# A change to a kernel

A Trainium2 kernel in raw Bass. Each change is traced through the code before it is run; then its result is given, and at the end why.

## The inputs

From the reference program:

~~~python
kernel_name = 'mk_lm_tower_d1_tok_ids4096_r4_9bf0c8'
~~~

The reference program's inputs, by name, type and shape:

~~~text
x: int32 [4, 512]
L0_tok_A: float32 [16, 50257]
L0_tok_B: float32 [1024, 16]
L0_attn_Wqk_w: float32 [256, 1024]
L0_attn_Wqk_b: float32 [256]
L0_attn_Wv_w: float32 [128, 1024]
L0_attn_Wv_b: float32 [128]
L0_attn_Wo_w: float32 [1024, 128]
L0_attn_Wo_b: float32 [1024]
L0_ffn_gate_q: int32 [3584, 1024]
L0_ffn_gate_s: float32 [3584, 8]
L0_ffn_up_q: int32 [3584, 1024]
L0_ffn_up_s: float32 [3584, 8]
L0_ffn_down_q: int32 [1024, 3584]
L0_ffn_down_s: float32 [1024, 28]
~~~

## The kernel

This version passes the check below. Parts that the changes do not touch are left out, as marked.

~~~python
from contextlib import ExitStack
import concourse.bass as bass
from concourse import mybir
ALU = mybir.AluOpType
ACT = mybir.ActivationFunctionType
AX = mybir.AxisListType
F32 = mybir.dt.float32
F16 = mybir.dt.float16
BF16 = mybir.dt.bfloat16
I32 = mybir.dt.int32
P = 128
def lm_tower_kernel(nc, ids, A_T, B_T, wqkv_T, qkv_b, wo_T, wo_b, gu_q, gu_s, dn_q, dn_s, out):
    NT = ids.shape[1]
    R, D = B_T.shape
    HD = wo_T.shape[0]
    H = 8
    E = HD // H
    KD = D // P
    NB = 4
    TB = NT // NB
    S = TB * P
    IT = gu_q.shape[0]
    BI = 2
    NBLK = IT // BI
    HALF = D // 2
    EPS = 1e-5
# ... lines 27 to 33 stand in the diff
        def sb(name, shape, dt):
            return ctx.enter_context(nc.sbuf_tensor(name, shape, dt))
        def sem(name):
            return ctx.enter_context(nc.semaphore(name))
        hres = sb("hres", [P, NT, D], F32)
        xT = sb("xT", [P, NB, KD, 2, S], F16)
        wreg = sb("wreg", [P, 2, 2, BI, 2, D], F16)
        wgu, wdn = wreg[:, 0], wreg[:, 1]
        zT = sb("zT", [P, 2, BI, 2, S], F16)
        gsc = sb("gsc", [P, 2, BI, 2, KD], F32)
        qst = sb("qst", [P, 2, HALF], I32)
        sst = sb("sst", [P, 2, HALF], F32)
        sums = sb("sums", [P, 11 * S], F32)
        accd = sums[:, 0:2 * BI * S].rearrange("p (a b c) -> p a b c", a=BI, b=2)
        acca = sums[:, 2 * BI * S:4 * BI * S].rearrange("p (a b c) -> p a b c", a=BI, b=2)
        tmpa = sums[:, 4 * BI * S:(4 * BI + 2) * S].rearrange("p (b c) -> p b c", b=2)
        tnh = sums[:, (4 * BI + 2) * S:(4 * BI + 3) * S]
        oT = sb("oT", [P, 2, P], F32)
        identf = sb("identf", [P, P], F32)
        identb = sb("identb", [P, P], BF16)
        ids_sb = sb("ids_sb", [P, NT], I32)
        low = sb("low", [P, NT, R], F32)
        lowx = sb("lowx", [P, NT, R], F32)
        lres = sb("lres", [P, NT, R], F32)
        lpart = sb("lpart", [P, 2, NT, R], BF16)
        yl = sb("yl", [P, NT, R], F32)
        st1 = sb("st1", [P, TB, 2, 6], F32)
        mv1 = sb("mv1", [P, TB, 2], F32)
        rs1 = sb("rs1", [P, NT], F32)
        rs2 = sb("rs2", [P, TB], F32)
# ... lines 64 to 74 stand in the diff
        sall = sb("sall", [P, 4], F32)
        sexp = sb("sexp", [P, 8], I32)
        spow = sb("spow", [P, 8], I32)
        flat = wreg[:, :, :, :, :, :].rearrange("p w q a b c -> p (w q a b c)").bitcast(F32)
        wqkv = flat[:, 0:KD * 3 * HD].rearrange("p (k n) -> p k n", k=KD)
        BT = flat[0:R, 3072:4096]
        BcT = flat[0:R, 4096:5120]
        Bs = hres[:, NT - 1, 0:D // 2].bitcast(BF16)
# ... lines 83 to 106 stand in the diff
        brow = hres[0:1, NT - 8, 0:2 * MC].rearrange("p (j c) -> p j c", j=2)
        bparts = hres[0:1, NT - 9, :].bitcast(BF16)[:, 0:3 * MC].rearrange("p (j c) -> p j c", j=3)
        bo = hres[0:1, 0:2, :]
        boparts = hres[0:1, NT - 11:NT - 9, :].rearrange("p a c -> p (a c)").bitcast(BF16)[:, 0:3 * D]\
            .rearrange("p (j c) -> p j c", j=3)
        Bres = hres[0:R, NT - 4, :]
        Bparts = hres[0:R, NT - 6:NT - 4, :].rearrange("p a c -> p (a c)").bitcast(BF16)[:, 0:3 * D]\
            .rearrange("p (j c) -> p j c", j=3)
        Mf = hres[0:R, NT - 13, 0:MC]
        Mres = hres[0:R, NT - 13, MC:2 * MC]
        Mparts = hres[0:R, NT - 7, :].bitcast(BF16)[:, 0:3 * MC].rearrange("p (j c) -> p j c", j=3)
        gs_ld = hres[:, NT - 3, 0:NBLK * BI * 2 * KD]
        ds_ld = hres[0:IT, NT - 14, :]
        banks = ctx.enter_context(nc.psum_tensor("banks", [P, 8, 512], F32))
        def bank(i, n=1):
            return banks[:, i, :] if n == 1 else banks[:, i:i + n, :]
# ... lines 123 to 134 left out
        ones_set = sem("ones_set")
# ... lines 136 to 144 left out
        Bs_in = sem("Bs_in")
# ... lines 146 to 157 left out
        part1_made = sem("part1_made")
        res1_made = sem("res1_made")
        part2_made = sem("part2_made")
        part3_made = sem("part3_made")
        v_made = sem("v_made")
        stacks_made = sem("stacks_made")
        stackT_ps = sem("stackT_ps")
        qT_made = sem("qT_made")
        kT_made = sem("kT_made")
# ... lines 167 to 181 stand in the diff
        oT_made = sem("oT_made")
        wo_ps = sem("wo_ps")
        h_made = sem("h_made")
        st2_made = sem("st2_made")
# ... lines 186 to 209 left out
        def tiles(eng, slot, head, lag):
            turns = (NT - head) // TB
            for s in range(head):
                slot(s, s, 0)
            with eng.Fori(0, turns) as i:
                for r in range(head, head + TB):
                    slot(i * TB + r, r, i)
            for s in range(head + turns * TB, NT + lag):
                slot(s, s, 0)
# ... lines 219 to 234 stand in the diff
        for p_, o_ in enumerate(OWNER):
            i_ = OWNER[:p_].count(o_)
            GROUPS.append((o_, i_, i_ % 2, i_ // 2 + (0 if o_ == "D" else ND // 2)))
        RING = 4
        LAG = BI + 1
        PER_BLK = NB * BI
# ... lines 241 to 246 left out
        def evac_wait(eng, s, p):
            o, i, _, _ = GROUPS[p]
            eng.wait_ge(dve_evac if o == "D" else act_evac, s * (ND if o == "D" else NA) + i + 1)
        def schedule(eng, slot):
            for s in range(LAG + 1):
                slot(s, s, s // PER_BLK)
# ... lines 253 to 277 left out
        def stand(eng):
            eng.sem_inc(waited, 1)
        @block.sync
        def _(sp):
# ... lines 282 to 284 left out
            sp.dma_start(brow[:, 0, 0:3 * HD], qkv_b).then_inc(bias_in, 16)
# ... lines 286 to 291 left out
            for g, j in enumerate((0, 1, 2, 0, 1, 0)):
                sp.dma_start(Bs[g * R:(g + 1) * R, :], Bparts[:, j, :]).then_inc(Bs_in, 16)
# ... lines 294 to 296 left out
            for j in range(3):
                sp.dma_start(Ms[KS + j:KS + j + 1, :], bparts[:, j, :]).then_inc(Ms_in, 16)
            sp.wait_ge(boparts_made, 1)
            for j in range(3):
                sp.dma_start(Bs[KS + j:KS + j + 1, :], boparts[:, j, :]).then_inc(Bs_in, 16)
# ... lines 302 to 339 left out
            for t in range(NT):
                sp.wait_ge(down_added, 2 + (NBLK - 1) * NT + t + 1)
                sp.dma_start(out[t * P:(t + 1) * P, :], hres[:, t, :]).then_inc(out_done, 16)
            sp.wait_ge(out_done, 16 * NT)
        @block.gpsimd
        def _(pool):
            pool.memset(identf[:, :], 0.0).then_inc(ident_step, 1)
            pool.memset(identb[:, :], 0.0).then_inc(ident_step, 1)
            pool.wait_ge(ident_step, 2)
            for m in (identf, identb):
                pool.affine_select(out=m[:, :], in_=m[:, :], compare_op=ALU.not_equal, fill=1.0, base=0,
                                   pattern=[[-1, P]], channel_multiplier=1).then_inc(ident_step, 1)
            pool.wait_ge(ids_in, 16)
            for t in range(NT):
                pool.indirect_dma_start(out=low[:, t, :], out_offset=None, in_=A_T,
# ... lines 355 to 390 stand in the diff
                pool.tensor_tensor(w[:, 1, :], sst[:, d % 2, :], w[:, 0, :], ALU.subtract)\
                    .then_inc(wlo_made, 1)
            def slot(s, r, B):
                it, pit, pz = r % BI, (r - 1) % BI, (r - 1) // BI % 2
                def add(i):
                    m = i % 2
                    pool.wait_ge(act_evac, s * NA + i + 1)
                    if i >= 4:
                        pool.wait_ge(pool_added, s * (NA - 2) + i - 3)
                    pool.tensor_tensor(acca[:, it, m, :], acca[:, it, m, :], tmpa[:, m, :], ALU.add)\
                        .then_inc(pool_added, 1)
                if has_z(r):
                    for m in range(2):
                        pool.wait_ge(dve_evac, (s - 1) * ND + ND - 1 + m)
                        pool.wait_ge(pool_added, (s - 1) * (NA - 2) + NA - 3 + m)
                        pool.tensor_tensor(accd[:, pit, m, :], accd[:, pit, m, :], acca[:, pit, m, :],
                                           ALU.add).then_inc(merged, 1)
                if has_groups(r):
                    for i in range(2, 4):
                        add(i)
                if has_z(r):
                    pool.wait_ge(zhi_made, s)
                    pool.tensor_tensor(zT[:, pz, pit, 1, :], accd[:, pit, 1, :], zT[:, pz, pit, 0, :],
                                       ALU.subtract).then_inc(zlo_made, 1)
                if has_groups(r):
                    for i in range(4, NA):
                        add(i)
                for d in prefetch(r)[1]:
                    split_lo(B + 1, (r // PER_BLK + 1) % 2, d)
            def norm_slot(s, r, i):
                if tile_live(r, 2):
# ... lines 422 to 426 left out
                    pool.tensor_tensor(nmr2[:, t:t + 1], nmean2[:, t:t + 1], rs2[:, t:t + 1], ALU.mult)\
# ... lines 428 to 431 left out
            schedule(pool, slot)
        @block.scalar
        def _(act):
            act.wait_ge(BcT_ps, 1)
            act.activation(Bc[:, :, :].rearrange("p k r -> p (k r)"), bank(6)[:, 0:KD * R], ACT.Copy)\
                .then_inc(Bc_made, 1)
            for c, dst in enumerate((lowTs0, lowTs)):
                for a in range(2):
                    act.wait_ge(lstackT_ps, 2 * c + a + 1)
                    act.activation(dst[0:KX, a * 1024:(a + 1) * 1024], bankb(4 + a)[0:KX, :], ACT.Copy)\
                        .then_inc(lowTs_made, 1)
            def qkv_slot(s, r, i):
                p = r % 2
# ... lines 445 to 453 stand in the diff
                    act.activation(kT[0:KX, bass.ds(b * H, H), t * P:(t + 1) * P] if not isinstance(s, int) else
                                   kT[0:KX, b * H:(b + 1) * H, t * P:(t + 1) * P],
                                   bankb(5 + 2 * (1 - p))[0:KX, :].rearrange("p (h s) -> p h s", h=H), ACT.Copy)\
                        .then_inc(kT_made, 1)
                if tile_live(r, 0):
# ... lines 459 to 481 stand in the diff
            def split_hi(B, par, d):
                act.wait_ge(w_made, B * DN_UNITS + d + 1)
                act.activation(dn_unit(par, d)[:, 0, :], sst[:, d % 2, :], ACT.Copy).then_inc(whi_made, 1)
            def slot(s, r, B):
                it, pit, pz, par = r % BI, (r - 1) % BI, (r - 1) // BI % 2, r // PER_BLK % 2
                for p, (o, i, m, k) in enumerate(GROUPS):
                    if o == "D" or not has_groups(r):
                        continue
                    if i == 0 and r % PER_BLK == 0:
                        act.wait_ge(gsc_in[par], gsc_loads(s, r, B))
                    act.wait_ge(group_ps, s * (ND + NA) + p + 1)
                    if i < 2:
                        dst = acca[:, it, m, :]
                        if r >= BI:
                            act.wait_ge(merged, s * 2 - 3 + m)
                    else:
                        dst = tmpa[:, m, :]
                        if r >= 1 or i >= 4:
                            act.wait_ge(pool_added, s * (NA - 2) + i - 3)
                    act.activation(dst, bank(p % RING), ACT.Copy, scale=gsc[:, par, it, m, k:k + 1])\
                        .then_inc(act_evac, 1)
                    if i == 1:
                        tanh(s, r)
                    if i == 3:
                        z_hi(s, r)
                if not has_groups(r):
                    tanh(s, r)
                    z_hi(s, r)
                for k in prefetch(r)[0]:
                    cast_gu(B + 1, 1 - par, k)
                for d in prefetch(r)[1]:
                    split_hi(B + 1, 1 - par, d)
# ... lines 514 to 520 left out
            def z_hi(s, r):
                if has_z(r):
                    act.wait_ge(zf_made, s)
                    act.activation(zT[:, (r - 1) // BI % 2, (r - 1) % BI, 0, :], accd[:, (r - 1) % BI, 1, :],
                                   ACT.Copy).then_inc(zhi_made, 1)
            def norm_slot(s, r, i):
                if tile_live(r, 0):
# ... lines 528 to 530 left out
                    act.activation(oT[:, r % 2, :], bank(r % 2)[:, 0:HD], ACT.Copy).then_inc(oT_made, 1)
                if tile_live(r, 3):
                    t, b = (r - 3) % TB, i + (r - 3) // TB
                    for j in range(2):
                        act.wait_ge(xsT_ps, s * 2 - 5 + j)
                        act.activation(xT[:, b, 4 * j:4 * j + 4, 0, t * P:(t + 1) * P],
                                       bank(6 + j).rearrange("p (k s) -> p k s", k=4),
                                       ACT.Copy).then_inc(xhi_made, 1)
                if tile_live(r, 1):
                    act.wait_ge(st2_made, s)
                    stand(act)
                    act.activation(hres[:, i * TB + (r - 1), :].rearrange("p (a c) -> p a c", a=2),
                                   bank(2 + 2 * ((r - 1) % 2), 2), ACT.Copy).then_inc(h_made, 1)
                if tile_live(r, 2):
# ... lines 545 to 550 left out
                    act.activation(xs[:, r % 2, :], hres[:, n, :], ACT.Identity, scale=rs2[:, t:t + 1],
                                   bias=nmr2[:, t:t + 1]).then_inc(xs_made, 1)
                if 2 * r < GU_UNITS:
                    for k in (2 * r, 2 * r + 1):
# ... lines 555 to 562 stand in the diff
        def _(dve):
            done = [0]
            def link(ins):
                done[0] += 1
                ins.then_inc(chain, 1)
                dve.wait_ge(chain, done[0])
            def fill(stack, parts):
                last = None
                for j, (a, c) in enumerate(((0, 3), (3, 5), (5, 6))):
                    last = dve.tensor_copy(stack[:, :, a:c, :],
                                           parts(j).unsqueeze(2).broadcast_to([P, stack.shape[1], c - a, E]))
                return last
            dve.wait_ge(BT_in, 16)
            dve.tensor_reduce(bmean[:, :], BT, AX.X, ALU.add).then_inc(Bc_step, 1)
            dve.wait_ge(Bc_step, 1)
            dve.tensor_scalar(bmean[:, :], bmean[:, :], 1.0 / D, None, ALU.mult).then_inc(Bc_step, 1)
            dve.wait_ge(Bc_step, 2)
            dve.tensor_scalar(BcT, BT, bmean[:, 0:1], None, ALU.subtract).then_inc(Bc_step, 1)
# ... lines 581 to 607 left out
            dve.memset(lstack[:, :, KS:KX], 1.0).then_inc(ones_set, 1)
# ... lines 609 to 625 left out
            dve.tensor_scalar(sexp[:, 4:5], sexp[:, 2:3], -1, 265, ALU.mult, ALU.add).then_inc(spow_step, 1)
            dve.tensor_tensor(sexp[:, 6:7], sexp[:, 0:1], sexp[:, 1:2], ALU.add).then_inc(spow_step, 1)
            dve.wait_ge(spow_step, 4)
            dve.tensor_tensor(sexp[:, 7:8], sexp[:, 6:7], sexp[:, 2:3], ALU.add).then_inc(spow_step, 1)
            dve.tensor_scalar(sexp[:, 5:6], sexp[:, 6:7], -1, 347, ALU.mult, ALU.add).then_inc(spow_step, 1)
            dve.wait_ge(spow_step, 6)
            dve.tensor_scalar(sexp[:, 7:8], sexp[:, 7:8], -252, 1, ALU.add, ALU.max).then_inc(spow_step, 1)
# ... lines 633 to 639 left out
            link(dve.tensor_tensor(yl[:, :, :], bank(0)[:, 0:NT * R].rearrange("p (n r) -> p n r", n=NT),
                                   low[:, :, :], ALU.mult))
            link(dve.tensor_reduce(rs1[:, :], yl[:, :, :], AX.X, ALU.add))
            link(dve.tensor_scalar(rs1[:, :], rs1[:, :], 0.0, 4.0 / D, ALU.max, ALU.mult))
            dve.tensor_scalar(rs1[:, :], rs1[:, :], EPS, None, ALU.add).then_inc(var1_made, 1)
            dve.wait_ge(bo_in, 16)
            link(dve.tensor_copy(boparts[:, 0, :], bo[:, 0, :]))
            link(dve.tensor_tensor(bo[:, 1, :], bo[:, 0, :], boparts[:, 0, :], ALU.subtract))
            link(dve.tensor_copy(boparts[:, 1, :], bo[:, 1, :]))
            dve.tensor_tensor(boparts[:, 2, :], bo[:, 1, :], boparts[:, 1, :], ALU.subtract)\
# ... lines 650 to 652 left out
            link(dve.scalar_tensor_tensor(out=lowx[:, :, :], in0=low[:, :, :], scalar=2.0,
                                          in1=rs1[:, :].unsqueeze(2).broadcast_to([P, NT, R]),
                                          op0=ALU.mult, op1=ALU.mult))
            low_stack(lowx[:, :, :])
# ... lines 657 to 669 stand in the diff
                    stand(dve)
                    qs = qstack[:, p, :, 0:KS].rearrange("p h (r e) -> p h r e", r=TERMS)
                    ks = kstack[:, p, :, 0:KS].rearrange("p h (r e) -> p h r e", r=TERMS)
                    def pt(j, x):
                        return part[:, p, j, x * HD:(x + 1) * HD].rearrange("p (h e) -> p h e", h=H)
                    fill(qs, lambda j: pt(j, 0))
# ... lines 676 to 684 stand in the diff
                    dve.tensor_copy(qT[0:KS, bass.ds(b * H, H), t * P:(t + 1) * P] if not isinstance(s, int) else
                                    qT[0:KS, b * H:(b + 1) * H, t * P:(t + 1) * P],
# ... lines 687 to 734 stand in the diff
                        t, b = (r - 3) % TB, i + (r - 3) // TB
                        dve.wait_ge(xhi_made, s * 2 - 5 + j)
                        xd = xT[:, b, 4 * j:4 * j + 4, :, t * P:(t + 1) * P]
                        dve.tensor_tensor(xd[:, :, 1, :], bank(6 + j)
                                          .rearrange("p (k s) -> p k s", k=4), xd[:, :, 0, :], ALU.subtract)\
                            .then_inc(xlo_made, 1)
                if tile_live(r, 0):
                    if r >= 2:
                        dve.wait_ge(oT_ps, s - 1)
                    dve.tensor_copy(o_cur[:, r % 2, :], o_sb[:, r % TB, i + r // TB, :]).then_inc(ocur_made, 1)
                t = (r - 1) % TB
                if tile_live(r, 1):
                    dve.wait_ge(wo_ps, s)
                    stand(dve)
                    for j in range(2):
                        x = dve.bn_stats(st1[:, t, j, :], bank(2 + 2 * ((r - 1) % 2) + j))
# ... lines 751 to 757 left out
                if tile_live(r, 1):
                    dve.wait_ge(dve_step, s)
                    dve.tensor_scalar(nmean2[:, t:t + 1], mv1[:, t, 0:1], -1.0, None, ALU.mult)
                    dve.tensor_scalar(rs2[:, t:t + 1], mv1[:, t, 1:2], XS ** -2, EPS * XS ** -2, ALU.mult, ALU.add)\
                        .then_inc(var2_made, 1)
                for d in first_down_units(r):
                    dequant(0, 0, d)
            def dequant(B, par, d):
                dve.wait_ge(q_in[d % 2], B * (8 * UNITS) + 8 * GU_UNITS + (d // 2 + 1) * 16)
                dve.wait_ge(s_in[d % 2], B * (8 * DN_UNITS) + (d // 2 + 1) * 16)
# ... lines 768 to 774 stand in the diff
                t = (r - LAG) // BI % NB * TB + (r - LAG) % BI * 2
                hv = hres[:, t + 1 if count[1] else t, :].rearrange("p (a c) -> p a c", a=2)
                dve.wait_ge(down_ps, count[0])
                dve.scalar_tensor_tensor(out=hv, in0=bank(4 + 2 * count[1], 2), scalar=spow[:, 7:8].bitcast(F32),
                                         in1=hv, op0=ALU.mult, op1=ALU.add).then_inc(down_added, 1)
            def slot(s, r, B):
# ... lines 781 to 787 left out
                def z():
                    if has_z(r):
# ... lines 790 to 795 left out
                        dve.scalar_tensor_tensor(out=accd[:, pit, 1, :], in0=tnh[:, :],
                                                 scalar=spow[:, 5:6].bitcast(F32), in1=accd[:, pit, 1, :],
                                                 op0=ALU.mult, op1=ALU.mult).then_inc(zf_made, 1)
# ... lines 799 to 803 left out
                for p, (o, i, m, k) in enumerate(GROUPS):
# ... lines 805 to 810 left out
                    if i < 2:
                        if r >= BI:
                            dve.wait_ge(zlo_made, s - 1)
                        dve.tensor_scalar(acc, bank(p % RING), sc, None, ALU.mult).then_inc(dve_evac, 1)
                    else:
                        dve.wait_ge(dve_evac, s * ND + i - 1)
                        dve.scalar_tensor_tensor(out=acc, in0=bank(p % RING), scalar=sc, in1=acc,
                                                 op0=ALU.mult, op1=ALU.add).then_inc(dve_evac, 1)
# ... lines 819 to 828 left out
        def _(pe):
            pe.wait_ge(ident_step, 4)
            pe.wait_ge(Bc_step, 3)
            for k in range(KD):
                i = pe.transpose(bank(6)[:, k * R:(k + 1) * R], BcT[:, k * P:(k + 1) * P], identf[0:R, 0:R])
# ... lines 834 to 836 left out
            for k in range(KD):
                pe.matmul(bank(7)[0:R, 0:3 * HD], Bc[:, k, :], wqkv[:, k, :], start=(k == 0), stop=(k == KD - 1))
            for k in range(KD):
                i = pe.matmul(bank(7)[0:R, 3 * HD:MC], Bc[:, k, :], Bc[:, k, :], start=(k == 0),
                              stop=(k == KD - 1))
            i.then_inc(M_ps, 1)
            def transpose_low(count):
                pe.wait_ge(lstack_made, count)
                for n in range(NT):
                    i = pe.transpose(bankb(4 + n // 8)[0:KX, n % 8 * P:(n % 8 + 1) * P], lstack[:, n, :],
                                     identb[:, :])
# ... lines 848 to 854 stand in the diff
                i = pe.matmul(bank(0)[:, n * R:(n + 1) * R], lowTs0[0:KS, n * P:(n + 1) * P],
                              Ms[0:KS, 3 * HD:MC], start=True, stop=True)
            i.then_inc(y_ps, 1)
            transpose_low(2)
# ... lines 859 to 865 stand in the diff
                if tile_live(r, 2):
                    pe.wait_ge(stacks_made, s - 1)
                    if r >= 4:
                        pe.wait_ge(qT_made, s - 3)
                        pe.wait_ge(kT_made, s - 3)
                    for j, (st, rows) in enumerate(((qstack, KS), (kstack, KX))):
                        for h in range(H):
                            x = pe.transpose(bankb(4 + 2 * (r % 2) + j)[0:rows, h * P:(h + 1) * P],
                                             st[:, r % 2, h, 0:rows], identb[:, :])
                    x.then_inc(stackT_ps, 1)
            tiles(pe, qkv_slot, 4, 3)
# ... lines 877 to 924 stand in the diff
                    pe.wait_ge(oT_made, s)
                    if r >= 3:
                        pe.wait_ge(h_made, s - 2)
                    ns = bass.ds((i * TB + (r - 1)) * P, P)
                    for j in range(2):
                        pe.matmul(bank(2 + 2 * p + j), lowTs0[0:KX, ns], Bs[0:KX, j * 512:(j + 1) * 512],
                                  start=True, stop=False)
                        x = pe.matmul(bank(2 + 2 * p + j), oT[:, p, :], woT[:, j * 512:(j + 1) * 512],
                                      start=False, stop=True)
                    x.then_inc(wo_ps, 1)
                if tile_live(r, 0):
                    pe.wait_ge(ocur_made, s + 1)
                    pe.transpose(bank(r % 2)[:, 0:HD], o_cur[:, r % 2, :], identf[:, :]).then_inc(oT_ps, 1)
                if tile_live(r, 3):
                    p = (r - 3) % 2
                    pe.wait_ge(xs_made, s - 2)
                    for j in range(2):
                        if r >= 4:
                            pe.wait_ge(xlo_made, s * 2 - 7 + j)
                        for k in range(4):
                            x = pe.transpose(bank(6 + j)[:, k * P:(k + 1) * P],
# ... lines 946 to 952 stand in the diff
            def slot(s, r, B):
                it, c, par = r % BI, r // BI % NB, r // PER_BLK % 2
                downs = []
                if LAG <= r < SLOTS + LAG:
                    dr = r - LAG
                    zpar, dpar, t0 = dr // BI % 2, dr // PER_BLK % 2, dr % BI * 2
                    downs = [(t, k, zp, wp, j) for t in range(2) for k in range(BI)
                             for zp, wp in ((0, 0), (0, 1), (1, 0)) for j in range(2)]
                half = len(downs) // 2
                def down(x):
                    t, k, zp, wp, j = downs[x]
                    if x == 0 and dr % PER_BLK == 0:
                        pe.wait_ge(wlo_made, B * DN_UNITS + DN_UNITS)
                    if x == 0 and dr % BI == 0:
                        pe.wait_ge(zlo_made, s - 1)
                    if x % half == 0:
                        pe.wait_ge(down_added, (s - LAG) * 2 + t + 1)
                    i = pe.matmul(bank(4 + 2 * t + j), zT[:, zpar, k, zp, (t0 + t) * P:(t0 + t + 1) * P],
                                  wdn[:, dpar, k, wp, j * 512:(j + 1) * 512],
                                  start=(k == 0 and (zp, wp) == (0, 0)),
                                  stop=(k == BI - 1 and (zp, wp) == (1, 0)))
                    if x % half == half - 1:
                        i.then_inc(down_ps, 1)
                for p, (o, _, m, k) in enumerate(GROUPS):
                    n = len(GROUPS)
                    for x in range(len(downs) * max(p - 2, 0) // (n - 2), len(downs) * max(p - 1, 0) // (n - 2)):
                        down(x)
                    if not has_groups(r):
                        continue
                    if p == 0 and r % PER_BLK < BI:
                        pe.wait_ge(gu_cast, B * GU_UNITS + (it + 1) * 4)
                    if p >= RING:
                        evac_wait(pe, s, p - RING)
                    elif r >= 1:
                        evac_wait(pe, s - 1, n + p - RING)
                    w = wgu[:, par, it, m, k * P:(k + 1) * P]
                    pe.matmul(bank(p % RING), w, xT[:, c, k, 0, :], start=True, stop=False)
                    pe.matmul(bank(p % RING), w, xT[:, c, k, 1, :], start=False, stop=True)\
                        .then_inc(group_ps, 1)
            schedule(pe, slot)
def kernel(x, L0_tok_A, L0_tok_B, L0_attn_Wqk_w, L0_attn_Wqk_b, L0_attn_Wv_w, L0_attn_Wv_b, L0_attn_Wo_w,
# ... lines 994 to 1000 left out
    D = L0_tok_B.shape[0]
    HD = L0_attn_Wv_w.shape[0]
# ... lines 1003 to 1034 left out
~~~

## The check

Each version is built for the chip and then run in the instruction-level simulator with its race detector on. The run must end, and the outputs must be finite and agree with the reference within bounds. A version can fail by a data race, a semaphore race, a deadlock, NaN or inf, wrong values, a read of memory that it has not written, or a refusal by the build. The simulator fills memory that was never written with NaN and refuses most reads of bytes that still belong to an earlier tile.

## Change 1, to the kernel above

~~~diff
--- before.py
+++ after.py
@@ -27,7 +27,9 @@
     TERMS = 6
     KS = TERMS * E
     KX = KS + 3
-    EXP_UP = 10.39
+    KM = KS + 2
+    HG = 4
+    VC = 32
     XS = 1024.0
     ctx = ExitStack()
     with ctx:
@@ -64,11 +66,9 @@
         nmean2 = sb("nmean2", [P, TB], F32)
         nmr2 = sb("nmr2", [P, TB], F32)
         mhalf = sb("mhalf", [P, NT], F32)
-        nmax = sb("nmax", [P, TB], F32)
-        nres = sb("nres", [P, TB], F32)
-        nparts = sb("nparts", [P, 2, 3, TB], BF16)
-        osum = sb("osum", [P, TB, E], F32)
-        rden = sb("rden", [P, TB], F32)
+        nmax = sb("nmax", [P, 2, TB], F32)
+        nparts = sb("nparts", [P, 2, 2, TB], BF16)
+        rden = sb("rden", [P, TB, HG], F32)
         bmean = sb("bmean", [R, 1], F32)
         Bc = sb("Bc", [P, KD, R], F32)
         smax = sb("smax", [P, 4], F32)
@@ -83,24 +83,24 @@
         MC = 3 * HD + R
         Ms = flat[:, 6656:6656 + MC // 2].bitcast(BF16)
         lowTs = flat[:, 6912:7936].bitcast(BF16)
-        part = flat[:, 0:1152].bitcast(BF16).rearrange("p (n j c) -> p n j c", n=2, j=3)
-        res1 = flat[:, 1152:1920].rearrange("p (n c) -> p n c", n=2)
+        part = flat[:, 0:768].bitcast(BF16).rearrange("p (n j c) -> p n j c", n=2, j=3)
+        res1 = flat[:, 1152:1664].rearrange("p (n c) -> p n c", n=2)
         stk = flat[:, 1920:1920 + 2 * H * KX].bitcast(BF16).rearrange("p (n x h c) -> p n x h c", n=2, x=2, h=H)
         qstack, kstack = stk[:, :, 0], stk[:, :, 1]
-        ex32 = flat[:, 0:4096].rearrange("p (n k s) -> p n k s", n=2, k=TB)
-        exhi = flat[:, 4096:6144].bitcast(F16).rearrange("p (n k s) -> p n k s", n=2, k=TB)
-        exlo = flat[:, 6144:8192].bitcast(F16).rearrange("p (n k s) -> p n k s", n=2, k=TB)
+        exa = flat[:, 0:HG * TB * S].rearrange("p (n k s) -> p n k s", n=HG, k=TB)
+        exb = hres[:, 0:2 * HG, :].rearrange("p a c -> p (a c)").rearrange("p (n k s) -> p n k s", n=HG, k=TB)
         zflat = zT[:, :, :, :, :].rearrange("p q a b c -> p (q a b c)").bitcast(F32)
         woT = zflat[:, 0:D]
         lowTs0 = zflat[:, D:2 * D].bitcast(BF16)
         lstack = hres[:, NT - 2, 0:NT * KX // 2].bitcast(BF16).rearrange("p (n c) -> p n c", n=NT)
-        VC = 3 * E + 1
-        vend = TB * NB * H * VC // 2
-        vparts = sums[:, 0:vend].bitcast(BF16).rearrange("p (t b h c) -> p t b h c", t=TB, b=NB, h=H)
+        vend = 2 * D
+        vx = hres[:, NT - 6:NT - 2, :].rearrange("p a c -> p (a c)")\
+            .rearrange("p (t b h c) -> p t b h c", t=TB, b=NB, h=H)
         o_sb = sums[:, vend:vend + NT * HD].rearrange("p (t b c) -> p t b c", t=TB, b=NB)
         o_cur = sums[:, vend + NT * HD:vend + (NT + 2) * HD].rearrange("p (n c) -> p n c", n=2)
+        oraw = sums[:, vend + (NT + 2) * HD:vend + (NT + 2) * HD + S]
         xs = sums[:, 0:2 * D].rearrange("p (n c) -> p n c", n=2)
-        vheads = vparts.rearrange("p t b h c -> p t (b h) c")
+        vheads = vx.rearrange("p t b h c -> p t (b h) c")
         xflat = xT[:, :, :, :, :].rearrange("p a b c d -> p (a b c d)").bitcast(BF16)
         qT = xflat[:, 0:NB * H * S].rearrange("p (u s) -> p u s", s=S)
         kT = xflat[:, NB * H * S:2 * NB * H * S].rearrange("p (u s) -> p u s", s=S)
@@ -167,15 +167,14 @@
         score_ps = sem("score_ps")
         max_made = sem("max_made")
         nparts_made = sem("nparts_made")
-        nres_made = sem("nres_made")
         maxrow_ps = sem("maxrow_ps")
         maxrow_made = sem("maxrow_made")
         scoreT_ps = sem("scoreT_ps")
-        exhi_made = sem("exhi_made")
-        exlo_dve = sem("exlo_dve")
-        exlo_pool = sem("exlo_pool")
+        ex_made = sem("ex_made")
         pv_ps = sem("pv_ps")
-        norm_step = sem("norm_step")
+        oraw_made = sem("oraw_made")
+        oq_ps = sem("oq_ps")
+        rden_made = sem("rden_made")
         o_made = sem("o_made")
         ocur_made = sem("ocur_made")
         oT_ps = sem("oT_ps")
@@ -219,16 +218,18 @@
         def tile_live(r, lag):
             return lag <= r < NT + lag
         NU = NB * H
-        def heads(eng, slot):
-            for s in range(4):
-                slot(s, s, 0)
-            with eng.Fori(0, (NU - 4) // 2) as i:
-                for r in (4, 5):
-                    slot(i * 2 + r, r, i)
-            for s in range(NU, NU + 4):
-                slot(s, s, 0)
-        def live(r, lag):
-            return lag <= r < NU + lag
+        NG = NU // HG
+        PV_LAG = 6
+        OUT_LAG = PV_LAG + HG
+        def heads(slot):
+            for u in range(NU + OUT_LAG):
+                slot(u)
+        def exps(u):
+            return (exa, exb)[u // HG % 2][:, u % HG]
+        def live(u, lag):
+            return lag <= u < NU + lag
+        def group_out(u):
+            return u >= OUT_LAG and (u - OUT_LAG) % HG == 0
         OWNER = "DADDADDADDADADAD"
         ND, NA = OWNER.count("D"), OWNER.count("A")
         GROUPS = []
@@ -355,36 +356,33 @@
                                         in_offset=bass.IndirectOffsetOnAxis(ap=ids_sb[:, t:t + 1], axis=0))\
                     .then_inc(low_in, 16)
             pool.memset(mhalf[:, :], -0.5).then_inc(ones_set, 1)
-            pool.memset(vparts[:, :, :, :, 3 * E:VC].rearrange("p t b h c -> p (t b h) c"), 1.0)\
-                .then_inc(ones_set, 1)
             pool.wait_ge(smax_made, 2)
             pool.partition_all_reduce(sall[:, 0:3], smax[:, 0:3], P, bass.bass_isa.ReduceOp.max)\
                 .then_inc(sall_made, 1)
-            pool.wait_ge(ones_set, 3)
+            pool.wait_ge(ones_set, 2)
             pool.wait_ge(var1_made, 1)
             pool.tensor_tensor(rs1[:, :], rs1[:, :], mhalf[:, :], ALU.pow).then_inc(rstd1_made, 1)
+            pool.wait_ge(Bs_in, 16 * (TERMS + 3))
+            vc = vx.rearrange("p t b h c -> p (t b h) c")
+            pool.memset(vc[:, :, E:E + 1], 1.0).then_inc(ones_set, 1)
+            pool.memset(vc[:, :, E + 1:VC], 0.0).then_inc(ones_set, 1)
             def qkv_slot(s, r, i):
                 if tile_live(r, 1):
-                    p, t, b = (r - 1) % 2, (r - 1) % TB, i + (r - 1) // TB
+                    p = (r - 1) % 2
                     pool.wait_ge(part2_made, s)
-                    pool.tensor_tensor(part[:, p, 2, 0:2 * HD], res1[:, p, 0:2 * HD], part[:, p, 1, 0:2 * HD],
+                    pool.tensor_tensor(part[:, p, 2, :], res1[:, p, :], part[:, p, 1, :],
                                        ALU.subtract).then_inc(part3_made, 1)
-                    pool.tensor_tensor(vparts[:, t, b, :, 2 * E:3 * E],
-                                       res1[:, p, 2 * HD:3 * HD].rearrange("p (h e) -> p h e", h=H),
-                                       part[:, p, 1, 2 * HD:3 * HD].rearrange("p (h e) -> p h e", h=H),
-                                       ALU.subtract).then_inc(v_made, 1)
             tiles(pool, qkv_slot, 4, 3)
-            def head_slot(s, r, i):
-                if live(r, 2):
-                    if r >= 4:
-                        pool.wait_ge(pv_ps, s - 3)
-                    pool.wait_ge(exhi_made, s * 2 - 3)
-                    pool.tensor_tensor(exlo[:, r % 2, 1, :], ex32[:, r % 2, 1, :], exhi[:, r % 2, 1, :],
-                                       ALU.subtract)
-                    pool.wait_ge(exhi_made, s * 2 - 2)
-                    pool.tensor_tensor(exlo[:, r % 2, 2:4, :], ex32[:, r % 2, 2:4, :], exhi[:, r % 2, 2:4, :],
-                                       ALU.subtract).then_inc(exlo_pool, 1)
-            heads(pool, head_slot)
+            def head_slot(u):
+                if live(u, 1):
+                    m, np_ = nmax[:, (u - 1) % 2, :], nparts[:, (u - 1) % 2]
+                    pool.wait_ge(max_made, u * TB)
+                    if u >= 3:
+                        pool.wait_ge(maxrow_ps, u - 2)
+                    pool.tensor_copy(np_[:, 0, :], m).then_inc(nparts_made, 1)
+                    pool.wait_ge(nparts_made, 2 * u - 1)
+                    pool.tensor_tensor(np_[:, 1, :], m, np_[:, 0, :], ALU.subtract).then_inc(nparts_made, 1)
+            heads(head_slot)
             def split_lo(B, par, d):
                 pool.wait_ge(whi_made, B * DN_UNITS + d + 1)
                 w = dn_unit(par, d)
@@ -445,9 +443,8 @@
                 if tile_live(r, 0):
                     if r >= 2:
                         act.wait_ge(stacks_made, s - 1)
-                        act.wait_ge(v_made, s - 1)
                     act.wait_ge(qkv_ps, s + 1)
-                    act.activation(part[:, p, 0, :], bank(p)[:, 0:3 * HD], ACT.Copy).then_inc(part1_made, 1)
+                    act.activation(part[:, p, 0, :], bank(p)[:, 0:2 * HD], ACT.Copy).then_inc(part1_made, 1)
                 if tile_live(r, 3):
                     t, b = (r - 3) % TB, i + (r - 3) // TB
                     act.wait_ge(stackT_ps, s - 2)
@@ -459,23 +456,25 @@
                     act.wait_ge(res1_made, s + 1)
                     act.activation(part[:, p, 1, :], res1[:, p, :], ACT.Copy).then_inc(part2_made, 1)
             tiles(act, qkv_slot, 4, 3)
-            def head_slot(s, r, i):
-                if live(r, 2) and r >= 4:
-                    act.wait_ge(exlo_dve, s - 3)
-                    act.wait_ge(exlo_pool, s - 3)
-                    act.wait_ge(pv_ps, s - 3)
+            def head_slot(u):
+                if group_out(u):
+                    g = (u - OUT_LAG) // HG
+                    act.wait_ge(pv_ps, g + 1)
+                    if g:
+                        act.wait_ge(oq_ps, g)
+                    act.activation(oraw[:, :], bank(7), ACT.Copy).then_inc(oraw_made, 1)
+                if live(u, 2) and u >= 2 + 2 * HG:
+                    act.wait_ge(pv_ps, (u - 2 - 2 * HG) // HG + 1)
                 for j in range(2):
-                    if live(r, 2):
-                        act.wait_ge(scoreT_ps, s * 2 - 3 + j)
-                        act.activation(ex32[:, r % 2, 2 * j:2 * j + 2, :], bank(2 + 2 * j, 2), ACT.Exp)
-                        act.activation(exhi[:, r % 2, 2 * j:2 * j + 2, :], bank(2 + 2 * j, 2), ACT.Exp)\
-                            .then_inc(exhi_made, 1)
-                    if j == 0 and live(r, 1):
-                        act.wait_ge(maxrow_ps, s)
-                        act.activation(qT[KS:KX, s - 1, :] if isinstance(s, int) else
-                                       qT[KS:KX, bass.ds(s - 1, 1), :].rearrange("p a s -> p (a s)"),
-                                       bank(6)[KS:KX, :], ACT.Copy).then_inc(maxrow_made, 1)
-            heads(act, head_slot)
+                    if live(u, 2):
+                        act.wait_ge(scoreT_ps, u * 2 - 3 + j)
+                        act.activation(exps(u - 2)[:, 2 * j:2 * j + 2, :], bank(2 + 2 * j, 2), ACT.Exp)\
+                            .then_inc(ex_made, 1)
+                    if j == 0 and live(u, 1):
+                        act.wait_ge(maxrow_ps, u)
+                        act.activation(qT[KS:KM, u - 1, :], bank(6)[KS:KM, :], ACT.Copy).then_inc(maxrow_made, 1)
+            act.wait_ge(Bs_in, 16 * (TERMS + 3))
+            heads(head_slot)
             def cast_gu(B, par, k):
                 act.wait_ge(q_in[k % 2], B * (8 * UNITS) + (k // 2 + 1) * 16)
                 act.activation(gu_unit(par, k), qst[:, k % 2, :], ACT.Copy).then_inc(gu_cast, 1)
@@ -555,8 +554,6 @@
                         cast_gu(0, 0, k)
                 for d in first_down_units(r):
                     split_hi(0, 0, d)
-            act.wait_ge(pv_ps, NU)
-            act.wait_ge(exlo_pool, NU)
             tiles(act, norm_slot, 5, 4)
             schedule(act, slot)
         @block.vector
@@ -657,13 +654,17 @@
             def qkv_slot(s, r, i):
                 if tile_live(r, 0):
                     p = r % 2
+                    t, b = r % TB, i + r // TB
                     if r >= 2:
-                        dve.wait_ge(v_made, s - 1)
+                        dve.wait_ge(part3_made, s - 1)
                     dve.wait_ge(part1_made, s + 1)
-                    dve.tensor_tensor(res1[:, p, :], bank(p)[:, 0:3 * HD], part[:, p, 0, :],
+                    dve.tensor_tensor(res1[:, p, :], bank(p)[:, 0:2 * HD], part[:, p, 0, :],
                                       ALU.subtract).then_inc(res1_made, 1)
+                    dve.tensor_scalar(vx[:, t, b, :, 0:E], bank(p)[:, 2 * HD:3 * HD]
+                                      .rearrange("p (h e) -> p h e", h=H), float(HD) ** -0.5, None, ALU.mult)\
+                        .then_inc(v_made, 1)
                 if tile_live(r, 1):
-                    p, t, b = (r - 1) % 2, (r - 1) % TB, i + (r - 1) // TB
+                    p = (r - 1) % 2
                     dve.wait_ge(part3_made, s)
                     if r >= 3:
                         dve.wait_ge(stackT_ps, s - 2)
@@ -676,9 +677,7 @@
                     dve.tensor_copy(ks[:, :, 0:6:3, :], pt(0, 1).unsqueeze(2).broadcast_to([P, H, 2, E]))
                     dve.tensor_copy(ks[:, :, 5, :], pt(0, 1))
                     dve.tensor_copy(ks[:, :, 1:5:3, :], pt(1, 1).unsqueeze(2).broadcast_to([P, H, 2, E]))
-                    dve.tensor_copy(ks[:, :, 2, :], pt(2, 1))
-                    dve.tensor_copy(vparts[:, t, b, :, 0:E], pt(0, 2))
-                    dve.tensor_copy(vparts[:, t, b, :, E:2 * E], pt(1, 2)).then_inc(stacks_made, 1)
+                    dve.tensor_copy(ks[:, :, 2, :], pt(2, 1)).then_inc(stacks_made, 1)
                 if tile_live(r, 3):
                     t, b = (r - 3) % TB, i + (r - 3) // TB
                     dve.wait_ge(stackT_ps, s - 2)
@@ -687,48 +686,25 @@
                                     bankb(4 + 2 * ((r - 3) % 2))[0:KS, :].rearrange("p (h s) -> p h s", h=H))\
                         .then_inc(qT_made, 1)
             tiles(dve, qkv_slot, 4, 3)
-            def head_slot(s, r, i):
-                po = bank(7)[:, 0:TB * VC].rearrange("p (t c) -> p t c", t=TB)
-                if live(r, 4):
-                    dve.wait_ge(pv_ps, s - 3)
-                    dve.tensor_scalar(rden[:, :], po[:, :, 3 * E], float(HD) ** 0.5, None, ALU.mult)\
-                        .then_inc(norm_step, 1)
-                    dve.tensor_reduce(osum[:, :, :], po[:, :, 0:3 * E].rearrange("p t (j e) -> p t e j", j=3),
-                                      AX.X, ALU.add)
-                    dve.wait_ge(norm_step, s * 2 - 7)
-                    dve.reciprocal(rden[:, :], rden[:, :]).then_inc(norm_step, 1)
+            def head_slot(u):
+                if group_out(u - 1):
+                    g = (u - 1 - OUT_LAG) // HG
+                    oq = bank(6).rearrange("p (t j c) -> p t j c", t=TB, j=HG)
+                    c0 = g * HG * E
+                    ov = o_sb.rearrange("p t b c -> p t (b c)")[:, :, c0:c0 + HG * E]
+                    dve.wait_ge(oq_ps, g + 1)
+                    dve.reciprocal(rden[:, :, :], oq[:, :, :, E]).then_inc(rden_made, 1)
+                    dve.wait_ge(rden_made, g + 1)
+                    dve.tensor_tensor(ov.rearrange("p t (j e) -> p t j e", j=HG), oq[:, :, :, 0:E],
+                                      rden[:, :, :].unsqueeze(3).broadcast_to([P, TB, HG, E]), ALU.mult)\
+                        .then_inc(o_made, 1)
                 for t in range(TB):
-                    if live(r, 0):
-                        dve.wait_ge(score_ps, s * TB + t + 1)
-                        dve.reduce_max(nmax[:, t:t + 1], bank(t % 2), AX.X, negate=True).then_inc(max_made, 1)
-                    if t == 0 and live(r, 4):
-                        dve.wait_ge(norm_step, s * 2 - 6)
-                        ov = o_sb.rearrange("p t b c -> p t (b c)")
-                        dve.tensor_tensor(ov[:, :, bass.ds((s - 4) * E, E)], osum[:, :, :],
-                                          rden[:, :].unsqueeze(2).broadcast_to([P, TB, E]), ALU.mult)\
-                            .then_inc(o_made, 1)
-                    if t == 2 and live(r, 2):
-                        dve.wait_ge(exhi_made, s * 2 - 3)
-                        if r >= 4:
-                            dve.wait_ge(pv_ps, s - 3)
-                        dve.tensor_tensor(exlo[:, r % 2, 0, :], ex32[:, r % 2, 0, :], exhi[:, r % 2, 0, :],
-                                          ALU.subtract).then_inc(exlo_dve, 1)
-                np_ = nparts[:, r % 2]
-                if live(r, 0):
-                    dve.wait_ge(max_made, s * TB + TB)
-                    if r >= 2:
-                        dve.wait_ge(maxrow_ps, s - 1)
-                    dve.tensor_copy(np_[:, 0, :], nmax[:, :]).then_inc(nparts_made, 1)
-                if live(r, 0):
-                    dve.wait_ge(nparts_made, s * 3 + 1)
-                    dve.tensor_tensor(nres[:, :], nmax[:, :], np_[:, 0, :], ALU.subtract).then_inc(nres_made, 1)
-                    dve.tensor_tensor(np_[:, 1, :], nmax[:, :], np_[:, 0, :], ALU.subtract)\
-                        .then_inc(nparts_made, 1)
-                    dve.wait_ge(nres_made, s + 1)
-                    dve.wait_ge(nparts_made, s * 3 + 2)
-                    dve.scalar_tensor_tensor(out=np_[:, 2, :], in0=nres[:, :], scalar=EXP_UP, in1=np_[:, 1, :],
-                                             op0=ALU.add, op1=ALU.subtract).then_inc(nparts_made, 1)
-            heads(dve, head_slot)
+                    if live(u, 0):
+                        if t == 0 and u >= 2:
+                            dve.wait_ge(nparts_made, 2 * (u - 1))
+                        dve.wait_ge(score_ps, u * TB + t + 1)
+                        dve.reduce_max(nmax[:, u % 2, t:t + 1], bank(t % 2), AX.X, negate=True).then_inc(max_made, 1)
+            heads(head_slot)
             def norm_slot(s, r, i):
                 def low_part(j):
                     if tile_live(r, 3):
@@ -768,7 +744,7 @@
                 dve.scalar_tensor_tensor(out=sst[:, d % 2, :], in0=qst[:, d % 2, :],
                                          scalar=spow[:, 4:5].bitcast(F32), in1=sst[:, d % 2, :],
                                          op0=ALU.mult, op1=ALU.mult).then_inc(w_made, 1)
-            dve.wait_ge(o_made, NU)
+            dve.wait_ge(o_made, NG)
             tiles(dve, norm_slot, 5, 4)
             dve.sem_inc(down_added, 2)
             def down_add(count, r):
@@ -848,7 +824,7 @@
                     if n % 8 == 7:
                         i.then_inc(lstackT_ps, 1)
                 pe.wait_ge(lowTs_made, 2 * count)
-            pe.wait_ge(ones_set, 3)
+            pe.wait_ge(ones_set, 2)
             transpose_low(1)
             pe.wait_ge(Ms_in, 16 * (TERMS + 3))
             for n in range(NT):
@@ -859,7 +835,7 @@
             def qkv_slot(s, r, i):
                 if tile_live(r, 0):
                     if r >= 2:
-                        pe.wait_ge(res1_made, s - 1)
+                        pe.wait_ge(v_made, s - 1)
                     pe.matmul(bank(r % 2)[:, 0:3 * HD], lowTs[0:KX, bass.ds(s * P, P)] if not isinstance(s, int) else
                               lowTs[0:KX, s * P:(s + 1) * P], Ms[0:KX, 0:3 * HD], start=True, stop=True)\
                         .then_inc(qkv_ps, 1)
@@ -877,48 +853,59 @@
             pe.wait_ge(qT_made, NT)
             pe.wait_ge(kT_made, NT)
             pe.wait_ge(v_made, NT)
-            def head_slot(s, r, i):
+            def head_slot(u):
                 def scores(t):
-                    if live(r, 0):
-                        if r or t >= 2:
-                            pe.wait_ge(max_made, s * TB + t - 1)
-                        pe.matmul(bank(t % 2), qT[0:KS, s, t * P:(t + 1) * P], kT[0:KS, s, :],
+                    if live(u, 0):
+                        if u or t >= 2:
+                            pe.wait_ge(max_made, u * TB + t - 1)
+                        pe.matmul(bank(t % 2), qT[0:KS, u, t * P:(t + 1) * P], kT[0:KS, u, :],
                                   start=True, stop=True).then_inc(score_ps, 1)
                 def scores_t(j):
-                    if live(r, 2):
+                    if live(u, 2):
                         if j == 0:
-                            pe.wait_ge(maxrow_made, s - 1)
-                        if r >= 3:
-                            pe.wait_ge(exhi_made, s * 2 - 5 + j)
+                            pe.wait_ge(maxrow_made, u - 1)
+                        if u >= 3:
+                            pe.wait_ge(ex_made, u * 2 - 5 + j)
                         for k in range(2):
-                            x = pe.matmul(bank(2 + 2 * j + k), kT[0:KX, s - 2, (2 * j + k) * P:(2 * j + k + 1) * P],
-                                          qT[0:KX, s - 2, :], start=True, stop=True)
+                            x = pe.matmul(bank(2 + 2 * j + k), kT[0:KM, u - 2, (2 * j + k) * P:(2 * j + k + 1) * P],
+                                          qT[0:KM, u - 2, :], start=True, stop=True)
                         x.then_inc(scoreT_ps, 1)
                 scores_t(0)
                 scores(0)
                 scores(1)
-                if live(r, 1):
-                    pe.wait_ge(nparts_made, s * 3)
-                    for t in range(TB):
-                        x = pe.matmul(bank(6)[KS:KX, t * P:(t + 1) * P], nparts[:, (r - 1) % 2, :, t],
-                                      identb[:, :], start=True, stop=True)
-                    x.then_inc(maxrow_ps, 1)
                 scores_t(1)
                 scores(2)
                 scores(3)
-                if live(r, 3):
-                    pe.wait_ge(exlo_dve, s - 2)
-                    pe.wait_ge(exlo_pool, s - 2)
-                    if r >= 4:
-                        pe.wait_ge(o_made, s - 3)
+                if live(u, 1):
+                    pe.wait_ge(nparts_made, u * 2)
+                    if u > OUT_LAG:
+                        pe.wait_ge(o_made, (u - OUT_LAG - 1) // HG + 1)
                     for t in range(TB):
-                        for k in range(TB):
-                            for part_, ex in enumerate((exhi, exlo)):
-                                x = pe.matmul(bank(7)[:, t * VC:(t + 1) * VC],
-                                              ex[:, (r - 3) % 2, k, t * P:(t + 1) * P], vheads[:, k, s - 3, :],
-                                              start=(k == 0 and part_ == 0), stop=(k == TB - 1 and part_ == 1))
-                    x.then_inc(pv_ps, 1)
-            heads(pe, head_slot)
+                        x = pe.matmul(bank(6)[KS:KM, t * P:(t + 1) * P], nparts[:, (u - 1) % 2, :, t],
+                                      identb[:, :], start=True, stop=True)
+                    x.then_inc(maxrow_ps, 1)
+                if live(u, PV_LAG):
+                    g, k = (u - PV_LAG) // HG, (u - PV_LAG) % HG
+                    if k == 0:
+                        pe.wait_ge(ex_made, 2 * HG * (g + 1))
+                        if g:
+                            pe.wait_ge(oraw_made, g)
+                    for j in range(HG):
+                        x = pe.matmul(bank(7)[VC * j:VC * (j + 1), :], vheads[:, k, g * HG + j, :],
+                                      exps(g * HG + j)[:, k, :], start=(k == 0), stop=(k == TB - 1))
+                    if k == TB - 1:
+                        x.then_inc(pv_ps, 1)
+                if group_out(u):
+                    g = (u - OUT_LAG) // HG
+                    pe.wait_ge(oraw_made, g + 1)
+                    if g:
+                        pe.wait_ge(o_made, g)
+                    pe.wait_ge(maxrow_made, min(u, NU))
+                    for t in range(TB):
+                        x = pe.transpose(bank(6)[:, t * P:(t + 1) * P], oraw[:, t * P:(t + 1) * P], identf[:, :])
+                    x.then_inc(oq_ps, 1)
+            pe.wait_ge(ones_set, 4)
+            heads(head_slot)
             def norm_slot(s, r, i):
                 if tile_live(r, 1):
                     p = (r - 1) % 2
@@ -946,7 +933,7 @@
                                              xs[:, p, (4 * j + k) * P:(4 * j + k + 1) * P], identf[:, :])
                         x.then_inc(xsT_ps, 1)
             pe.wait_ge(wo_in, 16)
-            pe.wait_ge(exhi_made, NU * 2)
+            pe.wait_ge(ex_made, NU * 2)
             pe.wait_ge(Bs_in, 16 * (TERMS + 3))
             tiles(pe, norm_slot, 5, 4)
             pe.wait_ge(xlo_made, NT * 2)
~~~

### Trace

1. Hunks in order.
- Constants: `EXP_UP` goes; `KM`, `HG=4`, `VC=32` come.
- Small tiles: `nmax` doubled, `nparts` down to two parts, `rden` gains a head axis.
- Views: `part`/`res1` shrink to 2*HD; `exa` covers `flat`, `exb` covers hres slots 0..7, `vx` hres slots NT-6..NT-3; `o_sb` moves and `oraw` is new in `sums`.
- Semaphores: `ex_made`, `oraw_made`, `oq_ps`, `rden_made` replace the exhi/exlo/norm/nres ones.
- `heads` is fully unrolled, 42 slots.
- Pool: ones for V move into `vx` after a `Bs_in` wait; head slots make `nparts`.
- ACT: smaller parts, exps in fp32, `oraw`; two waits before the norm phase go.
- DVE: V goes straight into `vx`; group normalisation; reduce_max.
- PE: PV by column tiles into bank 7, transposes into bank 6.

2. Sizes. `BT` gives D=1024; `lowTs` holds 2048 bf16, so NT=16, S=512, TB=4. `oT` gives HD=128, E=16; `Bs[g * R:(g + 1) * R]` against KS=6*E gives R=16. KS=96, KM=98, NU=32, NG=8. `exa`: 4*4*512=8192 = all of `flat` (16384 f16). `exb`: 8 slots of 1024 = 8192. `vx`: 4*4*8*32=4096 = slots 10..13. `part` 2*3*256 bf16 = 768 fp32; `res1` ends at 1664, before `stk` at 1920. `oraw` spans 2048+18*128=4352 to 4864, inside 11*512=5632. All fit.

3. QKV ring. Tile s: ACT writes part 0 after `stacks_made >= s-1`, DVE writes `res1` after `part3_made >= s-1`, so Pool has read tile s-2. PE reuses the bank after `v_made >= s-1`; that increment sits on the DVE's last bank read, behind `part1_made` for ACT's read. DVE is strict FIFO. Closed.

4. `ones_set`. Increments: DVE's lstack memset, Pool's `mhalf`, then two `vx` memsets. Could the latter satisfy a wait for 2 early? Pool itself passes `pool.wait_ge(ones_set, 2)` before issuing them, so 2 means the first two. PE's wait for 4 is the full total.

5. nmax and nparts. Pool at u=1 waits `max_made >= 4`, all of head 0; its two steps wait `nparts_made` 1, and PE waits 2. At u=3 it reuses parity 0 after `maxrow_ps >= 1`. DVE at u=2 waits `nparts_made >= 2` before rewriting nmax parity 0. Last, u=32: max_made 128, nparts_made 64. Counts agree.

6. Exps reuse. Head 8 at u=10 takes the bytes of head 0; ACT waits `pv_ps >= (10-10)//4+1 = 1`, set by PE at u=9. Head 9 likewise. `exa` overwrites Ms, lowTs, part and the stacks only after scoreT, which follows PE's waits for qT, kT and v at 16. `exb` overwrites boparts and bparts after ACT's new `Bs_in` wait of 144 and PE's earlier `Ms_in`.

7. Bank 7. Four groups open together at partitions 32j. The Trainium skill's PSUM page says a starting matmul clears bits only in the bank's written quadrants, so they do not clear one another. Group g+1 at u=6+4(g+1) waits `oraw_made >= g+1`; ACT issues that copy at the head of the same slot, needing pv from one slot earlier and, if g, `oq_ps >= g` from four slots earlier. No cycle.

8. Bank 6. At u=10 PE sends maxrow for head 9, waits `maxrow_made >= 10`, then transposes over the whole bank. At u=11 the maxrow write waits `o_made >= 1`; DVE does that output at the start of its slot 11, after `oq_ps >= 1`. Last group: u=38 for PE and ACT, u=39 for DVE, under 42. All eight groups finish, and DVE's wait for `NG` is met.

9. Removed waits before norm. ACT's `pv_ps` for all heads: at u=38 it waited `pv_ps >= 8`, so PE's reads of `exa`, `exb` and `vx` are over before `cast_gu` or hres writes. PE now waits `ex_made >= 64`, the total. Pool no longer reads exps.

10. Values. V is scaled by HD**-0.5 and column E is 1.0, so row E of each 32-row block is the denominator; the other columns are zeroed, so no unwritten byte reaches the matmul. The max is a common factor, so two parts suffice. Dropping EXP_UP goes with fp32 exps. Head u sits at columns u*E: c0=g*64 matches.

11. Now the new writes to `vx`. `Bparts` is hres[0:16, 10:12], 1536 fp32: all of slot 10 and half of 11. The readers outside the DVE are the six DMAs `sp.dma_start(Bs[g * R:(g + 1) * R, :], Bparts[:, j, :]).then_inc(Bs_in, 16)`. Tile 0 writes `vx[:, 0, 0, :, 0:E]`, which is slot 10, columns 0..255, partitions 0..15 included; tile 1 writes slot 11. What orders DVE after those reads?

12. DVE's waits there are `part1_made >= 1` and, only for r>=2, `part3_made`. Pool's `Bs_in` wait reaches DVE through part3, so tile 2 onward is covered; tiles 0 and 1 are not. Back from part1: ACT waits `qkv_ps`, PE waits `Ms_in` of 144, `lowTs_made` and `ones_set` of 2. Pool's `rstd1_made` is before its `Bs_in` wait. None carries Bs_in.

13. Could `Ms_in` stand in, since its last DMAs are issued later on SP's queue? The Trainium skill's DMA page says completion is not FIFO per issuing engine, and that the wait on the DMA's own semaphore is the order an author has. A later DMA's full count therefore proves nothing about the Bparts reads. In time the six reads probably finish early, but no printed line makes that an order. Left-out DVE lines 581-607 and 650-652 and the SP lines 294-296 might hold one; they are not guessed at.

14. Forecast. The ring, bank and deadlock counts close. The open place is DVE's write of `vx` for tiles 0 and 1 over `Bparts` while the Bs DMAs may be reading it. A race detector going by semaphores should report it first. The values would likely still be right, so a pass remains possible if a hidden wait exists or queue order is credited.

Verdict before the run: it fails with a data race (chance of passing: 40 in 100).

### Result

The version passed the check. It also gave the right result on a Trainium2 chip.

## Why change 1 passed

A near version failed with a data race:

~~~text
PsumBankConflict: PSUM bank conflict (core 0): PE WRITE(banks) and the earlier DVE READ(banks) both use PSUM bank 6, partitions 0-31, and nothing orders them: the earlier instruction is DVE instruction #357 and engine PE is only synchronized with DVE instructions through #355.
Prior Instruction I-4648 : DVE TensorTensor wait:S[rden_made]>=7 out=[dt.float32@sums_set+2432:[[5632, 128], [512, 4], [1, 64]]] in=[dt.float32@banks_set+3072:[[4096, 128], [32, 16], [1, 16]], dt.float32@rden_set:[[16, 128], [1, 16], [0, 16]]] op=AluOpType.mult  update:S[o_made]++1
[cut]
~~~

From that version to this one:

~~~diff
--- before.py
+++ after.py
@@ -899,4 +899,6 @@
                     g = (u - OUT_LAG) // HG
                     pe.wait_ge(oraw_made, g + 1)
+                    if g:
+                        pe.wait_ge(o_made, g)
                     pe.wait_ge(maxrow_made, min(u, NU))
                     for t in range(TB):
~~~

The thinnest place is bank 6, which holds both the maxrow rows and the transposed outputs, and which the DVE reads through `oq`. The next group's transposes must not start before those reads end.

For most groups the maxrow branch already gives this order: `pe.wait_ge(o_made, (u - OUT_LAG - 1) // HG + 1)`. But it sits under `live(u, 1)`, so it last runs at u=32, where it asks for (32-11)//4+1 = 6. Group 6 transposes at u=34 and needs 6, so it is covered. Group 7 transposes at u=38, when no maxrow is left, and needs 7. Its other waits, `oraw_made` and `maxrow_made`, do not order the DVE's bank 6 reads for group 6. Only `if g: pe.wait_ge(o_made, g)` does.

The near version lacks exactly those two lines. Its message names the DVE TensorTensor with `wait:S[rden_made]>=7`, hence g=6, writing at 2432 = 2048 + 6*64. The PE write is not named by id, but partitions 0-31 rule out the maxrow rows at 96 and 97, so it is a transpose, and the next one after group 6's is group 7's. The message states the bank rule, and the Trainium skill's PSUM page agrees: two engines in one bank and quadrant collide, reported there as a hardware error. The near version was not run on a chip.

The trace in hindsight. Step 13 went wrong. It treated DVE's `vx` write over `Bparts` as unordered because a later DMA's full count proves nothing. But the hazard is DVE writing over bytes a DMA reads, and the Trainium skill's DMA page says that within one queue of one SDMA engine a later completion does guarantee that earlier descriptors have finished reading. The printed code issues the `bparts` DMAs after the six Bs DMAs, and PE's `Ms_in` wait for all nine leads through `qkv_ps` and `part1_made` to DVE. Across engines this depends on which engines the nine DMAs use; the pass does not settle it for the chip in general. The overlap in step 11 is correctly counted, and the passing version has it.

Step 8 checked only u=10, u=11 and that the last group finishes. It never asked what orders group 7's transposes at u=38 after maxrow stops, and never quoted `pe.wait_ge(o_made, g)`.

To carry over. When a pipelined loop shares a PSUM bank between two writers, check the drain trips, where one writer's wait no longer runs, for a wait of the other's own. For an overwrite of a DMA's source, separate what the DMA page says of reads from what it says of writes.
